# A change to a kernel

A Trainium2 kernel in raw Bass. Each change is traced through the code before it is run; then its result is given, and at the end why.

## The inputs

From the reference program:

~~~python
kernel_name = 'mk_decoder_postln_d1_seqx_r8_d7e14a'
~~~

The reference program's inputs, by name, type and shape:

~~~text
x: float32 [2, 512, 128]
ctx_1024: float32 [2, 154, 128]
L0_attn_wq: float32 [128, 128]
L0_attn_wk: float32 [128, 128]
L0_attn_wv: float32 [128, 128]
L0_attn_in_proj_w: float32 [384, 128]
L0_attn_in_proj_b: float32 [384]
L0_attn_out_w: float32 [128, 128]
L0_attn_out_b: float32 [128]
L0_xattn_Wq: float32 [128, 128]
L0_xattn_bq: float32 [128]
L0_xattn_Wk: float32 [128, 128]
L0_xattn_bk: float32 [128]
L0_xattn_Wv: float32 [128, 128]
L0_xattn_bv: float32 [128]
L0_xattn_Wo: float32 [128, 128]
L0_xattn_bo: float32 [128]
L0_ffn_wg: float32 [8, 128]
L0_ffn_w1: float32 [8, 256, 128]
L0_ffn_w3: float32 [8, 256, 128]
L0_ffn_w2: float32 [8, 128, 256]
~~~

## The kernel

This version passes the check below. Parts that the changes do not touch are left out, as marked.

~~~python
import numpy as np
import concourse.bass as bass
from concourse import mybir
# ... lines 4 to 9 stand in the diff
AX = mybir.AxisListType
B, S, D = 2, 512, 128
SC = 154
H, HD = 16, 8
G = 4
NG = H // G
# ... lines 16 to 21 stand in the diff
SCP = 160
TAIL = SC - 128
# ... lines 24 to 26 left out
NU = 2 * B * NG
W_A = {n: i for i, n in enumerate(["wq", "wk", "wv", "iq", "iqs", "ik", "iks", "iv", "ivs", "out"])}
W_X = {n: i for i, n in enumerate(["q", "qs", "k", "ks", "v", "o"])}
# ... lines 30 to 35 left out
H_ID, H_MA, H_MB, H_SEL = 0, 128, 256, 384
# ... lines 37 to 39 left out
def a_banks(u):
# ... lines 41 to 47 left out
    blocks = [(i, j) for i in range(QT) for j in range(G)]
    return [(blocks[k:k + 3], SC) for k in range(0, QT * G, 3)]
def b_banks(u):
    if unit(u)[0] == 0:
        out = [[(0, j, 0)] for j in range(G)]
        out += [[(1, j, 0), (3, j, S - 128)] for j in range(G)]
# ... lines 54 to 112 stand in the diff
            at(t + 3.5, "XT", st, b)
            if st == 0:
# ... lines 115 to 117 left out
            else:
                at(t + 4.5, "LG", b)
# ... lines 120 to 127 stand in the diff
        for f in range(FT):
            at(end + FT * b + f, "F1", b, f)
# ... lines 130 to 132 left out
        at(t + 0.1, "YT", b)
        at(t + 0.2, "LN", 2, b)
# ... lines 135 to 141 stand in the diff
def job_numbers():
    numbers, n = {}, 0
    for item in PLAN:
        if item[0] in JOBS:
# ... lines 146 to 148 left out
JOB = job_numbers()
def layer_kernel(nc, xt_d, x_d, ctxt_d, wa_d, wx_d, wg_d, bcol_d, brow_d, c32_d, c16_d, tail_d, w1_d, w3_d, w2_d, out_d):
    scr_q = nc.dram_tensor("scr_q", [2 * B, NG, PARTS, 32, S], BF16, kind="Internal").ap()
    scr_k = nc.dram_tensor("scr_k", [B, NG, PARTS, 32, S], BF16, kind="Internal").ap()
    scr_c = nc.dram_tensor("scr_c", [B, NG, PARTS, 32, SCP], BF16, kind="Internal").ap()
    ctx = ExitStack()
    with ctx:
        def sb(name, shape, dt=FP32):
            return ctx.enter_context(nc.sbuf_tensor(name, shape, dt))
        def sem(name):
            return ctx.enter_context(nc.semaphore(name))
        xT = sb("xT", [128, B, S])
        x_tok = sb("x_tok", [128, B, QT, D])
        ctxt = sb("ctxt", [128, B, SC])
        wa = sb("wa", [128, len(W_A), 128])
        wx = sb("wx", [128, len(W_X), 128])
        wg = sb("wg", [128, E])
        bcol = sb("bcol", [128, 6])
        brow = sb("brow", [128, 4, 128])
# ... lines 168 to 188 stand in the diff
        ot_sb = sb("ot_sb", [128, S])
        z = sb("z", [128, QT, D])
# ... lines 191 to 193 left out
        top = sb("top", [128, QT, 8])
        tix = sb("tix", [128, QT, 8], U32)
# ... lines 196 to 209 stand in the diff
        psB = [ctx.enter_context(nc.psum_tensor(f"psB{i}", [128, 512], FP32)) for i in range(2)]
# ... lines 211 to 217 stand in the diff
        j_done = [sem("j_done0"), sem("j_done1")]
        s_p1 = sem("s_p1")
        s_p2 = sem("s_p2")
        s_p3 = sem("s_p3")
        s_cp1 = sem("s_cp1")
        s_cp2 = sem("s_cp2")
        s_cres = sem("s_cres")
        s_cp3 = sem("s_cp3")
        s_sw = [sem(f"s_sw{i}") for i in range(7)]
        s_st = [[sem(f"s_st{a}_{g}") for g in range(NG)] for a in range(2 * B)]
        s_ck = sem("s_ck")
        s_a = sem("s_a")
        s_ar = sem("s_ar")
        s_mp = sem("s_mp")
# ... lines 232 to 237 stand in the diff
        s_rs = sem("s_rs")
        s_x = sem("s_x")
# ... lines 240 to 245 stand in the diff
        s_gg = sem("s_gg")
        s_y = sem("s_y")
        s_yT = sem("s_yT")
        s_out = sem("s_out")
        s_dve = sem("s_dve")
        s_pool = sem("s_pool")
        block = ctx.enter_context(nc.Block())
        def job_done(eng, *item):
            n = JOB[(item[0], item[1:])] + JOBS[item[0]] - 1
# ... lines 255 to 293 stand in the diff
                    sp.dma_start(qst[PARTS * HD * a:PARTS * HD * (a + 1), b, G * g:G * g + G, :],
# ... lines 295 to 301 stand in the diff
                    sp.wait_ge(s_p2, n + 1)
                    sp.wait_ge(s_p3, n + 1)
                    dst = (scr_k if w == "k" else scr_q)[b]
                    for a in range(PARTS):
                        sp.dma_start(dst[:, a, :, :], part[:, n % 2, a, :]).then_inc(s_sw[n], 16)
                elif kind == "STACK" and args[0] == 0:
                    _, b = args
                    sp.wait_ge(s_sw[2 * b], 16 * PARTS)
                    sp.wait_ge(s_sw[2 * b + 1], 16 * PARTS)
# ... lines 311 to 317 stand in the diff
                    sp.wait_ge(s_cp1, 1)
                    sp.wait_ge(s_cp2, 1)
                    sp.wait_ge(s_cp3, 1)
                    for b in range(B):
                        for a in range(PARTS):
                            sp.dma_start(scr_c[b, :, a, :, :], partc[:, a, b, :]).then_inc(s_sw[4], 16)
# ... lines 324 to 330 left out
                elif kind == "STACK":
# ... lines 332 to 338 left out
                    sp.dma_start(qst[ROWS:ROWS + PARTS, b, :, :],
                                 bass.AP(tail_d.tensor, 0, [[2 * S, PARTS], [0, H], [1, S]])).then_inc(s_sw[5 + b], 16)
                    sp.wait_ge(s_sw[5 + b], 16 * (PARTS + 1))
                    for g in range(NG):
                        q_rows(1, b, g)
                elif kind == "MT":
                    u, = args
# ... lines 346 to 356 stand in the diff
                    sp.dma_start(out_d[b].rearrange("(i p) d -> p i d", p=128), x_tok[:, b, :, :]).then_inc(s_out, 16)
            sp.wait_ge(s_out, 16 * B)
        @block.gpsimd
        def _(pool):
            steps = [0]
            def link(ins):
# ... lines 363 to 383 stand in the diff
                    if k < len(a_banks(u)) - 1:
                        continue
# ... lines 386 to 389 left out
                    link(nc.gpsimd.tensor_copy(mpart[:, p, :, 0, :], negm[:, p, :, :]))
                    link(nc.gpsimd.tensor_tensor(mres[:, p, :, :], negm[:, p, :, :], mpart[:, p, :, 0, :], ALU.subtract))
# ... lines 392 to 397 stand in the diff
                    pool.wait_ge(s_mv, n + 1)
                    link(nc.gpsimd.tensor_scalar(mv[:, :, 1], mv[:, :, 1], EPS, None, ALU.add))
                    nc.gpsimd.tensor_tensor(rstd[:, :], mv[:, :, 1], c32[:, C_POW:C_POW + QT], ALU.pow).then_inc(s_rs, 1)
        @block.tensor
        def _(pe):
            def bank(n):
                if n >= 2:
                    pe.wait_ge(j_done[n % 2], n // 2)
                return psJ[n % 2]
            for item in PLAN:
# ... lines 408 to 421 stand in the diff
                                     stop=True).then_inc(j_full, 1)
                elif kind == "VH":
# ... lines 424 to 430 stand in the diff
                        for half, w in enumerate(("iv", "ivs")):
                            last = nc.tensor.matmul(ps[:, 128 * i:128 * i + 128], ab[:, n % 2, half, 128 * i:128 * i + 128],
                                                    wa[:, W_A[w], :], start=half == 0, stop=half == 1)
                    last.then_inc(j_full, 1)
# ... lines 435 to 439 left out
                elif kind == "CV":
# ... lines 441 to 443 left out
                    for b in range(B):
                        for j in range(G):
                            last = nc.tensor.matmul(ps[32 * j:32 * j + TAIL, 128 * (B + b):128 * (B + b) + 128],
                                                    ctxt[:, b, 128:SC], wx[:, W_X["v"], :], start=True, stop=True)
                    last.then_inc(j_full, 1)
                elif kind == "A":
                    u, k = args
                    st, b, g = unit(u)
# ... lines 452 to 459 stand in the diff
                    ps = psA[n % 2]
# ... lines 461 to 467 stand in the diff
                        nb = len(blocks)
                        diag = ps[:, 0:nb * width].rearrange("p (m w) -> p m w", m=nb)[:, :, width - 128:width]
                        last = nc.tensor.matmul(diag, iden16, c16[:, H_MA:H_MA + 128].unsqueeze(1).to_broadcast([128, nb, 128]),
                                                start=False, stop=True, skip_group_check=True)
                    last.then_inc(s_a, 1)
# ... lines 473 to 480 left out
                elif kind == "B":
# ... lines 482 to 486 left out
                    if n >= 2:
                        pe.wait_ge(s_e, n - 1)
                    ps = psB[n % 2]
                    blocks = b_banks(u)[k]
# ... lines 491 to 505 stand in the diff
                    else:
                        for j in range(G):
                            h = G * g + j
                            last = nc.tensor.matmul(ps[32 * j:32 * j + 32, :], kstc[:, b, h, 128:SCP], qst[:, b, h, :],
                                                    start=True, stop=True)
                        last.then_inc(s_b, 1)
                elif kind == "PV":
                    u, kt = args
                    st, b, g = unit(u)
                    po = psO[u % 2]
                    if kt == 0:
                        if st == 0 and g == 0:
                            job_done(pe, "VH", b)
                        if st == 1 and b == 0 and g == 0:
# ... lines 520 to 530 stand in the diff
                    elif kt == 0:
                        for j in range(G):
# ... lines 533 to 579 left out
                elif kind == "WT":
# ... lines 581 to 583 left out
                    for i in range(QT):
                        last = nc.tensor.transpose(ps[0:PARTS * E, 64 * i:64 * i + 64].bitcast(BF16),
                                                   gpart[:, i, :, :].rearrange("p a e -> p (a e)"), iden16)
                    last.then_inc(j_full, 1)
                elif kind == "BC":
# ... lines 589 to 591 left out
                    nc.tensor.matmul(ps[:, :], c16[0:PARTS * E, H_SEL + 128 * e:H_SEL + 128 * e + 128], gT[:, b, :],
                                     start=True, stop=True).then_inc(j_full, 1)
# ... lines 594 to 619 stand in the diff
                    ps = bank(JOB[item])
                    pe.wait_ge(s_yT, b + 1)
                    for i in range(QT):
                        last = nc.tensor.transpose(ps[:, 128 * i:128 * i + 128], yT[:, 128 * i:128 * i + 128], ident)
                    last.then_inc(j_full, 1)
        @block.scalar
        def _(act):
            def bank(n):
                act.wait_ge(j_full, n + 1)
# ... lines 629 to 640 stand in the diff
                    job_done(act, "H", b, w)
                    nc.scalar.activation(part[:, n % 2, 1, :], rest[:, n % 2, :], ACT.Copy).then_inc(s_p2, 1)
# ... lines 643 to 664 left out
                elif kind == "B":
# ... lines 666 to 668 left out
                    if k == 0 and u >= 2:
                        act.wait_ge(s_pv, u - 1)
                    act.wait_ge(s_b, n + 1)
                    ps = psB[n % 2]
# ... lines 673 to 682 stand in the diff
                        kt, j, _ = b_banks(u)[k][0]
                        dst, src = prob_at(u, kt, j), ps[:, :]
                    nc.scalar.activation(dst, src, ACT.Exp, scale=SCALE).then_inc(s_e, 1)
# ... lines 686 to 691 left out
                elif kind == "ONT":
                    st, b = args
                    ps = bank(JOB[item])
                    if (st, b) != (0, 0):
                        job_done(act, "OP", *divmod(2 * st + b - 1, 2))
                    free(JOB[item], nc.scalar.activation(ot_sb[:, :], ps[:, :], ACT.Copy))
# ... lines 698 to 707 stand in the diff
                    act.wait_ge(s_gd, b + 1)
                    nc.scalar.activation(gsm[:, 3, :], gsm[:, 2, :], ACT.Exp).then_inc(s_ge, 1)
                elif kind == "F1":
# ... lines 711 to 720 stand in the diff
                    act.wait_ge(s_y, FT * (b + 1))
                    if b == 1:
                        job_done(act, "YT", 0)
                    nc.scalar.activation(yT, psO[b][:, :], ACT.Copy).then_inc(s_yT, 1)
        @block.vector
        def _(dve):
            steps = [0]
            def link(ins):
                steps[0] += 1
                ins.then_inc(s_dve, 1)
                dve.wait_ge(s_dve, steps[0])
            def bank(n):
                dve.wait_ge(j_full, n + 1)
                return psJ[n % 2]
            def free(n, ins):
                ins.then_inc(j_done[n % 2], 1)
            for item in PLAN:
                kind, args = item
                if kind == "U":
# ... lines 740 to 746 stand in the diff
                        dve.wait_ge(j_full, JOB[before] + 1)
                    nc.vector.tensor_tensor(ab[:, n % 2, 0, :], ps[:, :], c32[:, C_CA:C_CA + S], ALU.mult)
                    free(JOB[item], nc.vector.tensor_tensor(ab[:, n % 2, 1, :], ps[:, :], c32[:, C_SA:C_SA + S], ALU.mult))
                elif kind == "H":
# ... lines 751 to 754 left out
                    nc.vector.scalar_tensor_tensor(out=rest[:, n % 2, :], in0=ps[:, :], scalar=bcol[:, n % 2:n % 2 + 1],
                                                   in1=part[:, n % 2, 0, :], op0=ALU.add, op1=ALU.subtract).then_inc(j_done[JOB[item] % 2], 1)
                    job_done(dve, *("H", b, w))
                    dve.wait_ge(s_p2, n + 1)
                    nc.vector.tensor_tensor(part[:, n % 2, 2, :], rest[:, n % 2, :], part[:, n % 2, 1, :], ALU.subtract).then_inc(s_p3, 1)
                elif kind == "VH":
# ... lines 761 to 770 stand in the diff
                    for k, c in enumerate((C_CK, C_SK)):
                        ps = bank(n + k)
# ... lines 773 to 775 left out
                        ins = nc.vector.scalar_tensor_tensor(out=tw(rest[:, k, 0:B * SC]), in0=tw(ps[:, 0:B * SC]), scalar=bcol[:, 4 + k:5 + k],
# ... lines 777 to 867 left out
                elif kind == "GATE":
# ... lines 869 to 894 left out
                    if b > 0:
                        job_done(dve, "WT", b - 1)
                    link(nc.vector.tensor_copy(gpart[:, :, 0, :], gw[:, 0, :, :]))
# ... lines 898 to 921 stand in the diff
    i = np.arange(D // 2, dtype=f)
# ... lines 923 to 925 left out
    c32 = np.zeros((128, NC32), f)
# ... lines 927 to 942 left out
    c16 = np.zeros((128, NC16), f)
# ... lines 944 to 955 left out
def kernel(**inputs):
# ... lines 957 to 962 left out
    wa = [a["L0_attn_wq"].T, a["L0_attn_wk"].T, a["L0_attn_wv"].T,
          iq[order].T, iq[order].T[swap2], ik[order].T, ik[order].T[swap2], iv.T, iv.T[swap2], a["L0_attn_out_w"].T]
    xq, xk = a["L0_xattn_Wq"], a["L0_xattn_Wk"]
    wx = [xq[order].T, xq[swap4][order].T, xk[order].T, xk[swap4][order].T, a["L0_xattn_Wv"].T, a["L0_xattn_Wo"].T]
    bq, bk = a["L0_xattn_bq"], a["L0_xattn_bk"]
    bcol = [ib[0:D][order], ib[D:2 * D][order], bq[order], bq[swap4][order], bk[order], bk[swap4][order]]
    brow = [ib[2 * D:], a["L0_attn_out_b"], a["L0_xattn_bv"], a["L0_xattn_bo"]]
    c32, c16, tail = constants()
# ... lines 971 to 980 left out
    args = [nc.dram_tensor(k + "_dram", v.shape, mybir.dt.from_np(v.dtype), kind="ExternalInput").ap() for k, v in arrays.items()]
# ... lines 982 to 985 left out
~~~

## The check

Each version is built for the chip and then run in the instruction-level simulator with its race detector on. The run must end, and the outputs must be finite and agree with the reference within bounds. A version can fail by a data race, a semaphore race, a deadlock, NaN or inf, wrong values, a read of memory that it has not written, or a refusal by the build. The simulator fills memory that was never written with NaN and refuses most reads of bytes that still belong to an earlier tile.

## Change 1, to the kernel above

~~~diff
--- before.py
+++ after.py
@@ -4,6 +4,7 @@
 from contextlib import ExitStack
 FP32 = mybir.dt.float32
 BF16 = mybir.dt.bfloat16
+FP32R = mybir.dt.float32r
 U32 = mybir.dt.uint32
 ALU = mybir.AluOpType
 ACT = mybir.ActivationFunctionType
@@ -16,6 +17,7 @@
 QT = S // 128
 E, I = 8, 256
 FT = E * I // 128
+WC = 4
 PARTS = 3
 ROWS = PARTS * PARTS * HD
 KR = 96
@@ -54,59 +56,67 @@
         out += [[(2, j, 0), (2, j + 1, 256)] for j in range(0, G, 2)]
         return out
     return [[(0, j, 0)] for j in range(G)] + [[(1, None, 0)]]
+def masks(u, kt):
+    return 2 * QT * u + {0: 2, 1: 4, 3: 6, 2: 8}[kt]
 def a_base(u):
     return sum(len(a_banks(v)) for v in range(u))
 def b_base(u):
     return sum(len(b_banks(v)) for v in range(u))
+P = dict(second=3.0, pace=4.0, ctx=40.0, gap=8.0, stack=6.0, mt=1.5, b=8.0, bc=6.0, pv=1.0,
+         w1=65.0, w3=115.0, w2=60.0)
 def make_plan():
     items = []
     n = [0]
     def at(t, kind, *args):
         items.append((t, n[0], kind, args))
         n[0] += 1
-    t = -60.0
     for b in range(B):
-        for w in ("q", "k"):
-            at(t, "U", b, w)
-            at(t + 1, "H", b, w)
-            t += 0.5
-        t += 2
-        at(t, "SPLIT", b, "q"); at(t + 0.1, "SPLIT", b, "k")
-        at(t + 0.2, "STACK", 0, b)
-        at(t + 0.3, "U", b, "v")
-        at(t + 0.4, "VH", b)
-        t += 2
-    at(t, "CK")
-    at(t + 0.1, "STACKCK")
-    at(t + 0.2, "CV")
+        t = -20.0 if b == 0 else P["second"]
+        d = 1.0 if b == 0 else P["pace"]
+        at(t, "U", b, "q")
+        at(t + d, "U", b, "k")
+        at(t + 2 * d, "H", b, "q")
+        at(t + 3 * d, "H", b, "k")
+        at(t + 3 * d + 0.1, "SPLIT", b, "q"); at(t + 3 * d + 0.2, "SPLIT", b, "k")
+        at(t + 3 * d + 0.3, "STACK", 0, b)
+        at(t + 4 * d, "U", b, "v")
+        at(t + 5 * d, "VH", b)
+    at(-13.7, "TAIL")
+    at(P["ctx"], "CK")
+    at(P["ctx"] + 0.1, "STACKCK")
+    at(P["ctx"] + 1, "CV")
     start, bt_end, stacked = 0.0, 0.0, {}
     for u in range(NU):
         st, b, g = unit(u)
         na = len(a_banks(u))
         nb = len(b_banks(u))
         if st == 1 and g == 0:
-            start = max(start, stacked[b] + STACK_LAG)
+            start = max(start + (P["gap"] if b == 0 else 0), stacked[b] + P["stack"])
         width = max(na, nb)
         for k in range(na):
             at(start + k, "A", u, k)
-        at(start + na + MT_LAG, "MT", u)
-        bt = max(start + na + B_LAG, bt_end)
+        at(start + na + P["mt"], "MT", u)
+        bt = max(start + na + (P["b"] if st == 0 else P["bc"]), bt_end)
         bt_end = bt + width
         step = width / nb
         for k in range(nb):
             at(bt + (k + 1) * step - 0.7, "B", u, k)
         if st == 0:
-            at(bt + 5 * step + PV_LAG, "PV", u, 0)
-            at(bt + 9 * step + PV_LAG, "PV", u, 1)
-            at(bt + 9.1 * step + PV_LAG, "PV", u, 3)
-            at(bt + 10.5 * step + PV_LAG, "PV", u, 2)
+            at(bt + 4 * step, "MK", u, 0)
+            at(bt + 8 * step, "MK", u, 1)
+            at(bt + 8.1 * step, "MK", u, 3)
+            at(bt + 10 * step, "MK", u, 2)
+            at(bt + 5 * step + P["pv"], "PV", u, 0)
+            at(bt + 9 * step + P["pv"], "PV", u, 1)
+            at(bt + 9.1 * step + P["pv"], "PV", u, 3)
+            at(bt + 10.5 * step + P["pv"], "PV", u, 2)
         else:
-            at(bt + 4.5 * step + PV_LAG, "PV", u, 0)
-            at(bt + 5.5 * step + PV_LAG, "PV", u, 1)
-        at(bt + width + PV_LAG + 1.5, "POC", u)
-        at(bt + width + PV_LAG + 3, "OT", u)
+            at(bt + 4.5 * step + P["pv"], "PV", u, 0)
+            at(bt + 5.5 * step + P["pv"], "PV", u, 1)
+        at(bt + width + P["pv"] + 1.5, "POC", u)
+        at(bt + width + P["pv"] + 3, "OT", u)
         if g == NG - 1:
-            t = bt + width + PV_LAG + 4.5
+            t = bt + width + P["pv"] + 4.5
             at(t, "ONT", st, b)
             at(t + 0.7, "OP", st, b)
             at(t + 0.9, "LN", st, b)
@@ -120,8 +130,13 @@
                 at(t + 5.2, "GATE", b)
                 at(t + 7.5, "WT", b)
         if u == NU - 1:
-            end = bt + width + PV_LAG + 2
+            end = bt + width + P["pv"] + 2
         start += width
+    at(P["w2"], "W2")
+    for c in range(2 * WC):
+        t = (P["w1"] if c < WC else P["w3"]) + 6 * (c % WC)
+        at(t - 5, "WD", c)
+        at(t, "WS", c)
     for b in range(B):
         for e in range(E):
             at(end + FT * b + 2 * e - 1.6, "BC", b, e)
@@ -135,7 +150,6 @@
         at(t + 0.3, "OUT", b)
     items.sort(key=lambda x: (x[0], x[1]))
     return [(kind, args) for _, _, kind, args in items]
-MT_LAG, B_LAG, PV_LAG, STACK_LAG = 1.5, 8.0, 1.0, 6.0
 PLAN = make_plan()
 JOBS = {"U": 1, "H": 1, "VH": 1, "CK": 2, "CV": 1, "MT": 1, "OT": 1, "ONT": 1, "OP": 1, "XT": 1,
         "CQ": 2, "LG": 1, "WT": 1, "BC": 1, "YT": 1}
@@ -168,21 +182,42 @@
         c32 = sb("c32", [128, NC32])
         c16 = sb("c16", [128, NC16], BF16)
         qst = sb("qst", [KR, B, H, S], BF16)
-        arena = sb("arena", [128, B, H, S], BF16)
-        kst = arena[0:KR, :, :, :]
+        kst = []
+        wparts = []
+        for b in range(B):
+            early = nc.sbuf_tensor(f"kst{b}", [KR, H, S], BF16)
+            kst.append(early.__enter__())
+            early.__exit__(None, None, None)
+            wparts.append([sb(f"w{2 * b + 1}{p}", [128, FT * 128], FP32R) for p in ("high", "low")])
         kstc = sb("kstc", [KR, B, H, SCP], BF16)
-        ab = sb("ab", [128, 2, 2, S])
+        early = nc.sbuf_tensor("ab", [128, 2, 2, S], FP32)
+        ab = early.__enter__()
+        early.__exit__(None, None, None)
+        x_high = sb("x_high", [128, B, S], FP32R)
+        x_low = sb("x_low", [128, B, S], FP32R)
         part = sb("part", [128, 2, PARTS, S], BF16)
         rest = sb("rest", [128, 2, S])
         partc = sb("partc", [128, PARTS, B, SCP], BF16)
-        v_sb = sb("v_sb", [128, B, QT, H, 32])
+        early = nc.sbuf_tensor("v0", [128, QT, H, 32], FP32)
+        v_sb = [early.__enter__()]
+        early.__exit__(None, None, None)
+        w2 = sb("w2", [128, FT * 128])
+        v_sb.append(sb("v1", [128, QT, H, 32]))
         vc_sb = sb("vc_sb", [128, B, H, 32])
         vblk = sb("vblk", [128, B, NG, G, 32])
         negm = sb("negm", [128, 2, QT, G])
         mres = sb("mres", [128, 2, QT, G])
         mpart = sb("mpart", [128, 2, QT, PARTS, G], BF16)
         mrow = sb("mrow", [PARTS * G, 2, S], BF16)
-        prob = sb("prob", [128, 2, G * (QT * (QT + 1) // 2) * 128])
+        prob = sb("prob", [128, 2, 5 * S])
+        early = nc.sbuf_tensor("prob_more", [128, 2, 5 * S], FP32)
+        prob_more = early.__enter__()
+        early.__exit__(None, None, None)
+        silu = sb("silu", [128, 2, S])
+        gated = sb("gated", [128, 2, S])
+        wbc = sb("wbc", [128, 2, S])
+        hid = sb("hid", [128, 4, S])
+        stage = sb("stage", [128, FT * 128 // WC])
         po_sb = sb("po_sb", [128, 2, S])
         rec = sb("rec", [128, 2, QT, G])
         onorm = sb("onorm", [128, QT, D])
@@ -196,14 +231,8 @@
         gsm = sb("gsm", [128, 6, QT])
         gw = sb("gw", [128, 3, QT, E])
         gpart = sb("gpart", [128, QT, PARTS, E], BF16)
-        gT = sb("gT", [PARTS * E, B, S], BF16)
-        w1 = arena[:, 0, 0:8, :].rearrange("p a b -> p (a b)").bitcast(FP32)
-        w3 = arena[:, 0, 8:16, :].rearrange("p a b -> p (a b)").bitcast(FP32)
-        w2 = arena[:, 1, 0:8, :].rearrange("p a b -> p (a b)").bitcast(FP32)
-        xg = prob[:, 0, 0:2 * S].rearrange("p (a t) -> p a t", a=2)
-        silu = prob[:, 0, 2 * S:4 * S].rearrange("p (a t) -> p a t", a=2)
-        gate = prob[:, 1, 0:4 * S].rearrange("p (a t) -> p a t", a=4)
-        yT = prob[:, 1, 4 * S:5 * S]
+        gT = part[0:PARTS * E, 0, 0:B, :]
+        yT = ot_sb[:, :]
         ident = c32[:, C_ID:C_ID + 128]
         iden16 = c16[:, H_ID:H_ID + 128]
         psA = [ctx.enter_context(nc.psum_tensor(f"psA{i}", [128, 512], FP32)) for i in range(2)]
@@ -211,7 +240,11 @@
         psO = [ctx.enter_context(nc.psum_tensor(f"psO{i}", [128, 512], FP32)) for i in range(2)]
         psJ = [ctx.enter_context(nc.psum_tensor(f"psJ{i}", [128, 512], FP32)) for i in range(2)]
         s_in = [sem(f"s_in{i}") for i in range(4)]
-        s_tail = sem("s_tail")
+        s_iq = sem("s_iq")
+        s_turn = sem("s_turn")
+        s_row = sem("s_row")
+        s_x1 = sem("s_x1")
+        s_tail = [sem(f"s_tail{i}") for i in range(B + 1)]
         s_zero = sem("s_zero")
         s_xb = sem("s_xb")
         j_full = sem("j_full")
@@ -232,6 +265,7 @@
         s_mr = [sem("s_mr0"), sem("s_mr1")]
         s_b = sem("s_b")
         s_e = sem("s_e")
+        s_mk = sem("s_mk")
         s_pv = sem("s_pv")
         s_po = sem("s_po")
         s_mv = sem("s_mv")
@@ -240,6 +274,11 @@
         s_gd = sem("s_gd")
         s_ge = sem("s_ge")
         s_gw = sem("s_gw")
+        s_w2 = sem("s_w2")
+        s_wh = sem("s_wh")
+        s_wl = sem("s_wl")
+        s_xh = sem("s_xh")
+        s_sg = sem("s_sg")
         s_h1 = sem("s_h1")
         s_h3 = sem("s_h3")
         s_si = sem("s_si")
@@ -255,39 +294,36 @@
             eng.wait_ge(j_done[n % 2], n // 2 + 1)
         def wait_stacks(eng, st, b, g):
             eng.wait_ge(s_st[2 * st + b][g], 16 * (6 if st == 0 else 3))
-            if st == 1:
+            if st == 0:
+                eng.wait_ge(s_tail[b], 16 * 4)
+            else:
                 eng.wait_ge(s_ck, 16 * B * PARTS)
+                eng.wait_ge(s_tail[B], 16 * 2 * B)
         def prob_at(u, kt, j):
             if unit(u)[0] == 0:
-                base = j * 1280 + [0, 512, 1024, 896][kt]
-                return prob[:, u % 2, base:base + S - 128 * kt]
+                half = (prob, prob_more)[j // 2]
+                base = j % 2 * 1280 + [0, 512, 1024, 896][kt]
+                return half[:, u % 2, base:base + S - 128 * kt]
             n = j if kt == 0 else G
             return prob[:, u % 2, n * S:(n + 1) * S]
         @block.sync
         def _(sp):
-            sp.dma_start(xT[:, :, :], xt_d).then_inc(s_in[0], 16)
-            sp.dma_start(wa[:, 0:7, :], wa_d[:, 0:7, :]).then_inc(s_in[0], 16)
-            sp.dma_start(c32[:, 0:2 * S], c32_d[:, 0:2 * S]).then_inc(s_in[0], 16)
-            sp.dma_start(bcol[:, :], bcol_d).then_inc(s_in[0], 16)
-            for b in range(B):
+            def tails(b):
                 for h in range(0, H, 8):
                     sp.dma_start(qst[ROWS:KR, b, h:h + 8, :],
-                                 bass.AP(tail_d.tensor, 0, [[2 * S, KR - ROWS], [0, 8], [1, S]])).then_inc(s_tail, 16)
-                    sp.dma_start(kst[ROWS:KR, b, h:h + 8, :],
-                                 bass.AP(tail_d.tensor, S, [[2 * S, KR - ROWS], [0, 8], [1, S]])).then_inc(s_tail, 16)
-            sp.dma_start(wa[:, 7:10, :], wa_d[:, 7:10, :]).then_inc(s_in[1], 16)
-            sp.dma_start(ctxt[:, :, :], ctxt_d).then_inc(s_in[1], 16)
-            sp.dma_start(wx[:, :, :], wx_d).then_inc(s_in[1], 16)
-            sp.dma_start(wg[:, :], wg_d).then_inc(s_in[1], 16)
-            sp.dma_start(c32[:, 2 * S:], c32_d[:, 2 * S:]).then_inc(s_in[1], 16)
-            sp.dma_start(c16[:, :], c16_d).then_inc(s_in[1], 16)
-            sp.dma_start(brow[:, :, :], bass.AP(brow_d.tensor, 0, [[0, 128], [1, 512]])).then_inc(s_in[1], 16)
-            sp.dma_start(x_tok[:, :, :, :], x_d.rearrange("b (i p) d -> p b i d", p=128)).then_inc(s_in[3], 16)
-            for b in range(B):
+                                 bass.AP(tail_d.tensor, 0, [[2 * S, KR - ROWS], [0, 8], [1, S]])).then_inc(s_tail[b], 16)
+                    sp.dma_start(kst[b][ROWS:KR, h:h + 8, :],
+                                 bass.AP(tail_d.tensor, S, [[2 * S, KR - ROWS], [0, 8], [1, S]])).then_inc(s_tail[b], 16)
+            sp.dma_start(xT[:, 0, :], xt_d[:, 0, :]).then_inc(s_in[0], 16)
+            sp.dma_start(wa[:, 0:3, :], wa_d[:, 0:3, :]).then_inc(s_in[0], 16)
+            sp.dma_start(wa[:, 3:7, :], wa_d[:, 3:7, :]).then_inc(s_iq, 16)
+            tails(0)
+            sp.dma_start(xT[:, 1, :], xt_d[:, 1, :]).then_inc(s_x1, 16)
+            def tails_c(b):
                 for h in range(0, H, 8):
                     sp.dma_start(kstc[ROWS:KR, b, h:h + 8, :],
                                  bass.AP(tail_d.tensor, (KR - ROWS) * 2 * S, [[SCP, KR - ROWS], [0, 8], [1, SCP]])
-                                 ).then_inc(s_tail, 16)
+                                 ).then_inc(s_tail[B], 16)
             def q_rows(st, b, g):
                 for a in range(PARTS):
                     off = (((2 * st + b) * NG + g) * PARTS + a) * 32 * S
@@ -295,7 +331,11 @@
                                  bass.AP(scr_q.tensor, off, [[0, PARTS], [G * S, HD], [1, G * S]])
                                  ).then_inc(s_st[2 * st + b][g], 16)
             for kind, args in PLAN:
-                if kind == "SPLIT":
+                if kind == "TAIL":
+                    tails(1)
+                    for b in range(B):
+                        tails_c(b)
+                elif kind == "SPLIT":
                     b, w = args
                     n = 2 * b + (w == "k")
                     sp.wait_ge(s_p1, n + 1)
@@ -311,7 +351,7 @@
                     for g in range(NG):
                         q_rows(0, b, g)
                         for a in range(PARTS):
-                            sp.dma_start(kst[PARTS * HD * a:PARTS * HD * (a + 1), b, G * g:G * g + G, :],
+                            sp.dma_start(kst[b][PARTS * HD * a:PARTS * HD * (a + 1), G * g:G * g + G, :],
                                          bass.AP(scr_k.tensor, (b * NG + g) * PARTS * 32 * S, [[G * S, PARTS * HD], [1, G * S]])
                                          ).then_inc(s_st[b][g], 16)
                 elif kind == "STACKCK":
@@ -346,11 +386,15 @@
                     st, b, g = unit(u)
                     job_done(sp, "MT", u)
                     sp.dma_start(qst[ROWS:ROWS + PARTS, b, G * g:G * g + G, :], mrow[:, u % 2, :]).then_inc(s_mr[u % 2], 16)
-                    if u == NG * B + 1:
-                        sp.wait_ge(s_e, b_base(2 * NG))
-                        sp.dma_start(w1, w1_d).then_inc(s_in[2], 16)
-                        sp.dma_start(w3, w3_d).then_inc(s_in[2], 16)
-                        sp.dma_start(w2, w2_d).then_inc(s_in[2], 16)
+                elif kind == "WD":
+                    c, = args
+                    if c > 0:
+                        sp.wait_ge(s_wl, c)
+                    cols = slice(c % WC * (FT * 128 // WC), (c % WC + 1) * (FT * 128 // WC))
+                    sp.dma_start(stage[:, :], (w1_d, w3_d)[c // WC][:, cols]).then_inc(s_in[2], 16)
+                elif kind == "W2":
+                    sp.wait_ge(s_pv, NG)
+                    sp.dma_start(w2[:, :], w2_d).then_inc(s_w2, 16)
                 elif kind == "OUT":
                     b, = args
                     sp.wait_ge(s_x, 4 + b + 1)
@@ -363,21 +407,24 @@
                 steps[0] += 1
                 ins.then_inc(s_pool, 1)
                 pool.wait_ge(s_pool, steps[0])
+            pool.dma_start(brow[:, :, :], bass.AP(brow_d.tensor, 0, [[0, 128], [1, 512]])).then_inc(s_row, 16)
+            pool.dma_start(x_tok[:, :, :, :], x_d.rearrange("b (i p) d -> p b i d", p=128)).then_inc(s_in[3], 16)
             link(nc.gpsimd.memset(partc[:, :, :, :], 0.0))
-            link(nc.gpsimd.memset(v_sb[:, 0, :, :, :], 0.0))
-            nc.gpsimd.memset(v_sb[:, 0, :, :, HD:HD + 1], 1.0).then_inc(s_zero, 1)
+            link(nc.gpsimd.memset(v_sb[0][:, :, :, :], 0.0))
+            nc.gpsimd.memset(v_sb[0][:, :, :, HD:HD + 1], 1.0).then_inc(s_zero, 1)
             pool.wait_ge(s_in[3], 16)
-            pool.wait_ge(s_in[1], 16 * 7)
+            pool.wait_ge(s_row, 16)
             nc.gpsimd.tensor_tensor(x_tok[:, :, :, :].rearrange("p b i d -> p (b i) d"),
                                     x_tok[:, :, :, :].rearrange("p b i d -> p (b i) d"),
                                     brow[:, 1:2, :].to_broadcast([128, B * QT, D]), ALU.add).then_inc(s_xb, 1)
-            link(nc.gpsimd.memset(v_sb[:, 1, :, :, :], 0.0))
-            nc.gpsimd.memset(v_sb[:, 1, :, :, HD:HD + 1], 1.0).then_inc(s_zero, 1)
+            link(nc.gpsimd.memset(v_sb[1][:, :, :, :], 0.0))
+            nc.gpsimd.memset(v_sb[1][:, :, :, HD:HD + 1], 1.0).then_inc(s_zero, 1)
             link(nc.gpsimd.memset(vc_sb[:, :, :, :], 0.0))
             nc.gpsimd.memset(vc_sb[:, :, :, HD:HD + 1], 1.0).then_inc(s_zero, 1)
             link(nc.gpsimd.memset(vblk[:, :, :, :, :], 0.0))
             for j in range(G):
                 nc.gpsimd.memset(vblk[32 * j:32 * j + TAIL, :, :, j, HD:HD + 1], 1.0).then_inc(s_zero, 1)
+                pool.wait_ge(s_zero, 3 + j + 1)
             for kind, args in PLAN:
                 if kind == "A":
                     u, k = args
@@ -392,6 +439,30 @@
                     link(nc.gpsimd.tensor_copy(mpart[:, p, :, 1, :], mres[:, p, :, :]))
                     nc.gpsimd.tensor_tensor(mpart[:, p, :, 2, :], mres[:, p, :, :], mpart[:, p, :, 1, :],
                                             ALU.subtract).then_inc(s_mp, 1)
+                elif kind == "MK":
+                    u, kt = args
+                    need = {0: 4, 1: 8, 3: 8, 2: 10}[kt]
+                    pool.wait_ge(s_e, b_base(u) + need)
+                    base = [0, 512, 1024, 896][kt]
+                    for half in (prob, prob_more):
+                        diag = half[:, u % 2, :].rearrange("p (j c) -> p j c", j=2)[:, :, base:base + 128]
+                        nc.gpsimd.affine_select(out=diag, in_=diag, pattern=[[0, 2], [1, 128]], compare_op=ALU.is_ge, fill=0.0,
+                                                base=0, channel_multiplier=-1).then_inc(s_mk, 1)
+                elif kind == "WS":
+                    c, = args
+                    cols = slice(c % WC * (FT * 128 // WC), (c % WC + 1) * (FT * 128 // WC))
+                    pool.wait_ge(s_wh, c + 1)
+                    nc.gpsimd.tensor_tensor(wparts[c // WC][1][:, cols], stage[:, :], wparts[c // WC][0][:, cols].bitcast(FP32),
+                                            ALU.subtract).then_inc(s_wl, 1)
+                elif kind == "F1":
+                    b, f = args
+                    n = FT * b + f
+                    pool.wait_ge(s_si, n + 1)
+                    job_done(pool, "BC", b, f // 2)
+                    if n >= 2:
+                        pool.wait_ge(s_gg, n - 1)
+                    nc.gpsimd.tensor_tensor(gated[:, n % 2, :], silu[:, n % 2, :], wbc[:, (E * b + f // 2) % 2, :],
+                                            ALU.mult).then_inc(s_sg, 1)
                 elif kind == "LN":
                     st, b = args
                     n = 2 * st + b
@@ -408,14 +479,19 @@
                 kind, args = item
                 if kind == "U":
                     b, w = args
-                    if b == 0 and w == "q":
-                        pe.wait_ge(s_in[0], 16 * 4)
+                    if w == "q":
+                        if b == 0:
+                            pe.wait_ge(s_in[0], 16 * 2)
+                        else:
+                            pe.wait_ge(s_x1, 16)
                     ps = bank(JOB[item])
                     nc.tensor.matmul(ps[:, :], wa[:, W_A["w" + w], :], xT[:, b, :], start=True, stop=True).then_inc(j_full, 1)
                 elif kind == "H":
                     b, w = args
                     n = 3 * b + (w == "k")
                     ps = bank(JOB[item])
+                    if n == 0:
+                        pe.wait_ge(s_iq, 16 * 2)
                     job_done(pe, "U", b, w)
                     nc.tensor.matmul(ps[:, :], wa[:, W_A["i" + w], :], ab[:, n % 2, 0, :], start=True, stop=False)
                     nc.tensor.matmul(ps[:, :], wa[:, W_A["i" + w + "s"], :], ab[:, n % 2, 1, :], start=False,
@@ -424,7 +500,7 @@
                     b, = args
                     n = 3 * b + 2
                     if b == 0:
-                        pe.wait_ge(s_in[1], 16 * 7)
+                        pe.wait_ge(s_in[1], 16 * 6)
                     ps = bank(JOB[item])
                     job_done(pe, "U", b, "v")
                     for i in range(QT):
@@ -452,8 +528,7 @@
                     if k == 0:
                         wait_stacks(pe, st, b, g)
                         if u == 0:
-                            pe.wait_ge(s_in[1], 16 * 7)
-                            pe.wait_ge(s_tail, 16 * 12)
+                            pe.wait_ge(s_in[1], 16 * 6)
                     n = a_base(u) + k
                     if n >= 2:
                         pe.wait_ge(s_ar, n - 1)
@@ -461,7 +536,7 @@
                     blocks, width = a_banks(u)[k]
                     for m, (i, j) in enumerate(blocks):
                         h = G * g + j
-                        keys = kst[:, b, h, 0:width] if st == 0 else kstc[:, b, h, 0:SC]
+                        keys = kst[b][:, h, 0:width] if st == 0 else kstc[:, b, h, 0:SC]
                         last = nc.tensor.matmul(ps[:, m * width:(m + 1) * width], qst[:, b, h, 128 * i:128 * i + 128], keys,
                                                 start=m == 0, stop=st == 1 and m == len(blocks) - 1, skip_group_check=True)
                     if st == 0:
@@ -491,15 +566,10 @@
                     if st == 0:
                         for m, (kt, j, c) in enumerate(blocks):
                             h = G * g + j
-                            nc.tensor.matmul(ps[:, c:c + S - 128 * kt], kst[:, b, h, 128 * kt:128 * kt + 128],
-                                             qst[:, b, h, 128 * kt:S], start=m == 0, stop=False, skip_group_check=True)
-                        if len(blocks) == 1:
-                            diag, mask = ps[:, 0:128], c16[:, H_MB:H_MB + 128]
-                        else:
-                            step = blocks[1][2]
-                            diag = bass.AP(ps[:, :].tensor, 0, [[512, 128], [step, 2], [1, 128]])
-                            mask = c16[:, H_MB:H_MB + 128].unsqueeze(1).to_broadcast([128, 2, 128])
-                        nc.tensor.matmul(diag, iden16, mask, start=False, stop=True, skip_group_check=True).then_inc(s_b, 1)
+                            last = nc.tensor.matmul(ps[:, c:c + S - 128 * kt], kst[b][:, h, 128 * kt:128 * kt + 128],
+                                                    qst[:, b, h, 128 * kt:S], start=m == 0, stop=m == len(blocks) - 1,
+                                                    skip_group_check=True)
+                        last.then_inc(s_b, 1)
                     elif blocks[0][0] == 0:
                         h = G * g + blocks[0][1]
                         nc.tensor.matmul(ps[:, :], kstc[:, b, h, 0:128], qst[:, b, h, :], start=True, stop=True).then_inc(s_b, 1)
@@ -520,11 +590,13 @@
                             job_done(pe, "CV")
                         if u >= 2:
                             pe.wait_ge(s_po, u - 1)
-                    need = {0: 4, 1: 8, 3: 8, 2: 10}[kt] if st == 0 else 4 + kt
-                    pe.wait_ge(s_e, b_base(u) + need)
+                    if st == 0:
+                        pe.wait_ge(s_mk, masks(u, kt))
+                    else:
+                        pe.wait_ge(s_e, b_base(u) + 4 + kt)
                     if st == 0:
                         for j in range(G):
-                            last = nc.tensor.matmul(po[32 * j:32 * j + 32, 128 * kt:S], v_sb[:, b, kt, G * g + j, :],
+                            last = nc.tensor.matmul(po[32 * j:32 * j + 32, 128 * kt:S], v_sb[b][:, kt, G * g + j, :],
                                                     prob_at(u, kt, j), start=kt == 0, stop=kt == 2, skip_group_check=True)
                         if kt == 2:
                             last.then_inc(s_pv, 1)
@@ -594,26 +666,29 @@
                 elif kind == "F1":
                     b, f = args
                     n = FT * b + f
+                    cols = slice(128 * f, 128 * f + 128)
                     if n == 0:
-                        pe.wait_ge(s_in[2], 16 * 3)
+                        pe.wait_ge(s_wl, 2 * WC)
                     if n < 2:
                         pe.wait_ge(s_ar, a_base(NU))
                         pe.wait_ge(s_e, b_base(NU))
-                    else:
-                        pe.wait_ge(s_si, n - 1)
-                    nc.tensor.matmul(psA[n % 2][:, :], w1[:, 128 * f:128 * f + 128], xT[:, b, :], start=True, stop=True).then_inc(s_h1, 1)
-                    if n >= 2:
-                        pe.wait_ge(s_gg, n - 1)
-                    job_done(pe, "BC", b, f // 2)
-                    nc.tensor.matmul(psB[n % 2][:, :], w3[:, 128 * f:128 * f + 128], xg[:, (E * b + f // 2) % 2, :], start=True,
-                                     stop=True).then_inc(s_h3, 1)
+                    if f == 0:
+                        job_done(pe, "XT", 1, b)
+                    for w, ps, done in ((0, psA, s_h1), (1, psB, s_h3)):
+                        if n >= 2:
+                            pe.wait_ge((s_si, s_gg)[w], n - 1)
+                        high, low = wparts[w]
+                        nc.tensor.matmul(ps[n % 2][:, :], high[:, cols], x_high[:, b, :], start=True, stop=False)
+                        nc.tensor.matmul(ps[n % 2][:, :], high[:, cols], x_low[:, b, :], start=False, stop=False)
+                        nc.tensor.matmul(ps[n % 2][:, :], low[:, cols], x_high[:, b, :], start=False, stop=True).then_inc(done, 1)
                 elif kind == "F2":
                     b, f = args
                     n = FT * b + f
                     if f == 0:
                         pe.wait_ge(s_po, NU)
+                        pe.wait_ge(s_w2, 16)
                     pe.wait_ge(s_gg, n + 1)
-                    nc.tensor.matmul(psO[b][:, :], w2[:, 128 * f:128 * f + 128], gate[:, n % 4, :], start=f == 0,
+                    nc.tensor.matmul(psO[b][:, :], w2[:, 128 * f:128 * f + 128], hid[:, n % 4, :], start=f == 0,
                                      stop=f == FT - 1).then_inc(s_y, 1)
                 elif kind == "YT":
                     b, = args
@@ -629,12 +704,22 @@
                 return psJ[n % 2]
             def free(n, ins):
                 ins.then_inc(j_done[n % 2], 1)
+            act.dma_start(c32[:, 0:2 * S], c32_d[:, 0:2 * S]).then_inc(s_turn, 16)
+            act.dma_start(bcol[:, :], bcol_d).then_inc(s_iq, 16)
+            act.dma_start(wa[:, 7:10, :], wa_d[:, 7:10, :]).then_inc(s_in[1], 16)
+            act.dma_start(c16[:, :], c16_d).then_inc(s_in[1], 16)
+            act.dma_start(ctxt[:, :, :], ctxt_d).then_inc(s_in[1], 16)
+            act.dma_start(wx[:, :, :], wx_d).then_inc(s_in[1], 16)
+            act.dma_start(wg[:, :], wg_d).then_inc(s_in[1], 16)
+            act.dma_start(c32[:, 2 * S:], c32_d[:, 2 * S:]).then_inc(s_in[1], 16)
             for item in PLAN:
                 kind, args = item
                 if kind == "H":
                     b, w = args
                     n = 2 * b + (w == "k")
                     ps = bank(JOB[item])
+                    if n == 0:
+                        act.wait_ge(s_iq, 16 * 2)
                     if n >= 2:
                         act.wait_ge(s_sw[n - 2], 16 * PARTS)
                     nc.scalar.activation(part[:, n % 2, 0, :], ps[:, :], ACT.Identity, bias=bcol[:, n % 2:n % 2 + 1]).then_inc(s_p1, 1)
@@ -673,10 +758,12 @@
                     if st == 0:
                         kt, j, _ = b_banks(u)[k][0]
                         if kt == 2:
-                            dst = prob[:, u % 2, 1280 * j:1280 * (j + 2)].rearrange("p (j c) -> p j c", j=2)[:, :, 1024:1280]
+                            half = (prob, prob_more)[j // 2]
+                            dst = half[:, u % 2, :].rearrange("p (j c) -> p j c", j=2)[:, :, 1024:1280]
                             src = ps[:, :].rearrange("p (j c) -> p j c", j=2)
                         elif kt == 1:
-                            dst, src = prob[:, u % 2, 1280 * j + 512:1280 * j + 1024], ps[:, :]
+                            half, c = (prob, prob_more)[j // 2], j % 2 * 1280
+                            dst, src = half[:, u % 2, c + 512:c + 1024], ps[:, :]
                         else:
                             dst, src = prob_at(u, 0, j), ps[:, :]
                     else:
@@ -698,10 +785,31 @@
                 elif kind == "XT":
                     st, b = args
                     ps = bank(JOB[item])
-                    free(JOB[item], nc.scalar.activation(xT[:, b, :], ps[:, :], ACT.Copy))
+                    if st == 1:
+                        nc.scalar.activation(xT[:, b, :], ps[:, :], ACT.Copy)
+                        nc.scalar.activation(x_high[:, b, :], ps[:, :], ACT.Copy).then_inc(s_xh, 1)
+                    else:
+                        free(JOB[item], nc.scalar.activation(xT[:, b, :], ps[:, :], ACT.Copy))
+                elif kind == "WS":
+                    c, = args
+                    cols = slice(c % WC * (FT * 128 // WC), (c % WC + 1) * (FT * 128 // WC))
+                    act.wait_ge(s_in[2], 16 * (c + 1))
+                    act.wait_ge(s_e, b_base(NG * (c // WC + 1)))
+                    nc.scalar.activation(wparts[c // WC][0][:, cols], stage[:, :], ACT.Copy).then_inc(s_wh, 1)
+                elif kind == "BC":
+                    b, e = args
+                    n = E * b + e
+                    if n == 0:
+                        act.wait_ge(s_pv, B * NG)
+                    if n >= 2:
+                        act.wait_ge(s_sg, 2 * (n - 1))
+                    ps = bank(JOB[item])
+                    free(JOB[item], nc.scalar.activation(wbc[:, n % 2, :], ps[:, :], ACT.Copy))
                 elif kind == "WT":
                     b, = args
                     ps = bank(JOB[item])
+                    if b == 0:
+                        act.wait_ge(s_sw[6], 16 * (PARTS + 1))
                     free(JOB[item], nc.scalar.activation(gT[:, b, :], ps[0:PARTS * E, 0:256].bitcast(BF16), ACT.Copy))
                 elif kind == "GATE":
                     b, = args
@@ -711,10 +819,8 @@
                     b, f = args
                     n = FT * b + f
                     act.wait_ge(s_h1, n + 1)
-                    if n == 0:
-                        act.wait_ge(s_pv, NU)
                     if n >= 2:
-                        act.wait_ge(s_gg, n - 1)
+                        act.wait_ge(s_sg, n - 1)
                     nc.scalar.activation(silu[:, n % 2, :], psA[n % 2][:, :], ACT.Silu).then_inc(s_si, 1)
                 elif kind == "YE":
                     b, = args
@@ -740,7 +846,7 @@
                     b, w = args
                     n = 3 * b + "qkv".index(w)
                     if n == 0:
-                        dve.wait_ge(s_in[0], 16 * 4)
+                        dve.wait_ge(s_turn, 16)
                     ps = bank(JOB[item])
                     if n >= 2:
                         before = [i for i in PLAN if i[0] in ("H", "VH")][n - 2]
@@ -761,10 +867,10 @@
                     b, = args
                     ps = bank(JOB[item])
                     dve.wait_ge(s_zero, b + 1)
-                    dve.wait_ge(s_in[1], 16 * 7)
+                    dve.wait_ge(s_row, 16)
                     tiles = lambda x: x.rearrange("p (i h d) -> p i h d", i=QT, h=H)
                     bias = brow[:, 0, :].rearrange("p (h d) -> p h d", h=H).unsqueeze(1).to_broadcast([128, QT, H, HD])
-                    free(JOB[item], nc.vector.tensor_tensor(v_sb[:, b, :, :, 0:HD], tiles(ps[:, :]), bias, ALU.add))
+                    free(JOB[item], nc.vector.tensor_tensor(v_sb[b][:, :, :, 0:HD], tiles(ps[:, :]), bias, ALU.add))
                 elif kind == "CK":
                     n = JOB[item]
                     tw = lambda x: x.rearrange("p (b t) -> p b t", b=B)
@@ -898,24 +1004,19 @@
                     link(nc.vector.tensor_tensor(gw[:, 2, :, :], gw[:, 0, :, :], gpart[:, :, 0, :], ALU.subtract))
                     link(nc.vector.tensor_copy(gpart[:, :, 1, :], gw[:, 2, :, :]))
                     nc.vector.tensor_tensor(gpart[:, :, 2, :], gw[:, 2, :, :], gpart[:, :, 1, :], ALU.subtract).then_inc(s_gw, 1)
-                elif kind == "BC":
-                    b, e = args
-                    n = E * b + e
-                    ps = bank(JOB[item])
-                    if n == 0:
-                        dve.wait_ge(s_pv, NU)
-                    if n >= 2:
-                        dve.wait_ge(s_h3, 2 * (n - 1))
-                    ins = nc.vector.tensor_tensor(xg[:, n % 2, :], ps[:, :], xT[:, b, :], ALU.mult)
-                    free(JOB[item], ins)
+                elif kind == "XT" and args[0] == 1:
+                    _, b = args
+                    dve.wait_ge(s_xh, b + 1)
+                    ps = bank(JOB[item])
+                    free(JOB[item], nc.vector.tensor_tensor(x_low[:, b, :], ps[:, :], x_high[:, b, :].bitcast(FP32), ALU.subtract))
                 elif kind == "F1":
                     b, f = args
                     n = FT * b + f
-                    dve.wait_ge(s_si, n + 1)
+                    dve.wait_ge(s_sg, n + 1)
                     dve.wait_ge(s_h3, n + 1)
                     if n >= 4:
                         dve.wait_ge(s_y, n - 3)
-                    nc.vector.tensor_tensor(gate[:, n % 4, :], psB[n % 2][:, :], silu[:, n % 2, :], ALU.mult).then_inc(s_gg, 1)
+                    nc.vector.tensor_tensor(hid[:, n % 4, :], psB[n % 2][:, :], gated[:, n % 2, :], ALU.mult).then_inc(s_gg, 1)
 _ATTN_Q = [8 * (4 * (p // 32) + p % 4) + p % 32 // 4 for p in range(128)]
 def constants():
     f = np.float32
~~~

### Trace

1. Hunks in order.
 - FP32R, WC = 4 and `masks(u, kt)` are new; the plan is rewritten with kinds TAIL, MK, W2, WD, WS.
 - SBUF: `kst` becomes two early-freed tensors overlaid by `w1high/w1low` and `w3high/w3low`. `ab` is overlaid by `x_high`/`x_low` and later tensors, `v0` by `w2`, and `prob_more` by `silu, gated, wbc, hid, stage`. `gT` aliases `part`, and `yT` aliases `ot_sb`.
 - Semaphores: s_iq, s_turn, s_row, s_x1, s_tail list, s_mk, s_w2, s_wh, s_wl, s_xh, s_sg.
 - Sync: loads are split, with WD and W2 added. Pool: DMAs, MK, WS, F1. PE: F1 uses three float32r matmuls for each of w1 and w3, and the mask matmul of B is gone. ACT: loads, XT split, WS, BC. DVE: XT low part, F1.

2. Overlay sizes per partition. `kst{b}` is 16*512*2 = 16384 bytes; each w part is 2048*4 = 8192, two make 16384, an exact cover. `ab` is 2*2*512*4 = 8192; x_high and x_low are 4096 each, exact. `v0` is 4*16*32*4 = 8192 and w2 is 8192, exact. `prob_more` is 2*2560*4 = 20480; silu, gated and wbc take 4096 each (12288), hid takes 8192 (to 20480), so `stage` (512*4 = 2048) lies past `prob_more`. Thus stage overlays nothing. Total space: the old arena was 32768, and kst now has the same; ab is the same; v_sb 16384 the same; prob was 2*5120*4 = 40960, now 20480+20480; stage adds 2048; gT (2 KiB) goes. Growth is about zero.

3. Start-up loads. s_in[0] gets 2 increments of 16 (xT half, wa 0:3); PE waits 32. s_iq gets wa 3:7 and bcol: 32, waited by PE and ACT at H n = 0. s_turn gets c32[:, 0:2S], waited by DVE at U n = 0. s_in[1] counts wa 7:10, c16, ctxt, wx, wg, c32 rest: 6, waited at 96. s_row gets brow. s_in[3] gets x_tok. DVE `H` reads bcol: its bank wait j_full follows PE's H, which waited s_iq 32, so the order is transitive. C_CA and C_SA at c32[:, 0:2S] are covered by s_turn. Counts agree.

4. Other readers of brow, which left s_in[1]. DVE VH waits s_row. Pool waits s_row. CV and OP read brow rows 2, 3 on DVE after VH in program order. Other readers of c32's tail (C_CK, C_SK in CK on DVE; C_POW on Pool; ident on PE): formerly Pool waited `s_in[1], 16 * 7` before the loop, covering c32's C_POW. Now Pool waits only s_in[3] and s_row. Is C_POW still ordered? Pool's LN waits s_mv from DVE, which follows OP on PE, which follows PE's VH wait of s_in[1] 96; transitively ordered. DVE formerly waited s_in[1] in VH; now DVE CK reads C_CK after its bank wait j_full from PE's CK, which follows PE's VH(0) in PE order (VH(0) at t = -15, CK at 40), so ordered. ident and iden16 on PE follow VH too. DVE's bcol columns 4, 5 are ordered as well. GATE and others on DVE stand later. Closed.

5. Pool memset order: does s_zero remain sound? Increments: v0, v1, vc, then four vblk. The added `pool.wait_ge(s_zero, 3 + j + 1)` serialises them. The final total is 7, as before. The first three: v0's ones has no wait after it, and then v1's ones could complete before v0's? `link(memset v1)` comes between and waits s_pool; the Trainium skill says Pool cores are not ordered between instructions, but an instruction completes when all eight cores are done, and the link waits for a later instruction's completion on every core, each core running its share in order. DVE's wait `s_zero, b + 1` then holds. v_sb[0]'s memset precedes its ones with a link, as before.

6. The plan's order across engines. All engines walk one PLAN. For b = 0: U q -20, U k -19, H q -18, H k -17, SPLIT -16.9/-16.8, STACK -16.7, U v -16, VH -15. TAIL -13.7. For b = 1: start 3, pace 4: U q 3, U k 7, H q 11, H k 15, SPLIT 15.1, STACK 15.3, U v 19, VH 23. The bank numbering by JOB follows PLAN order. MT(u) etc. are interleaved.

7. DVE U with n >= 2 waits on the PE read of ab slot n % 2: `before = [H, VH in PLAN][n-2]`. The list order is H q0, H k0, VH0, H q1, H k1, VH1; n = 2 (v, 0) waits H q0; n = 3 (q, 1) waits H k0; n = 4 waits VH0; n = 5 waits H q1. Slots n%2: 2→0 used by U q0 and H q0. Matches. `dve.wait_ge(j_full, JOB[before] + 1)` is met since PE posts in order. H q0 comes before U v0 in PLAN. OK.

8. Deadlock over psJ banks: `bank(n)` on PE waits j_done[n%2] >= n//2, i.e. job n-2 freed. U q, U k, then H q waits U q's free, and `job_done(pe, "U", b, w)`. H's free is the DVE one (`then_inc(j_done...)`), which is preceded by ACT's part write s_p1. All engines take the same order, so a cycle would need an engine waiting for a later plan item. ACT's H for b = 1 waits `s_sw[n-2], 48` (SP's SPLIT at -16.9), earlier. Fine.

9. A units of u = 0 start at 0; na = ceil(16/3) = 6 banks? `blocks` is cut by 3 for the cross form; the st = 0 count is in left-out lines. B has 4+4+2 = 10 banks for st = 0 and 5 for st = 1. `unit(u)` is left out; `stacked[b]` is used when st == 1 and g == 0, so order is self 0, self 1, cross 0, cross 1 or similar: `job_done(act, "OP", *divmod(2*st+b-1, 2))` and `if st == 1 and b == 0 and g == 0: job_done CV` agree, and Pool's LN uses n = 2*st+b.  NG = 4, NU = 16. Self units are u = 0..7, b = u // 4. The old code's `b_base(2 * NG)` for "all self B done" confirms it.

10. kst overlay. WS chunk c on ACT writes `wparts[c // WC][0]` after `act.wait_ge(s_e, b_base(NG * (c // WC + 1)))`: c < 4 waits s_e >= b_base(4), all exps of units 0..3, which follow all B matmuls reading kst[0]. A matmuls of kst[0] for u < 4: A(u) runs before B(u) in PLAN and on PE in order; matmuls complete in program order by the Trainium skill, so s_b's semaphore on B implies A reads done. Good for high. `low` is written by Pool after s_wh, transitively after. The kst[0] DMA writers (tails, stack) are waited by PE's wait_stacks. Closed. w3 over kst[1]: waits b_base(8). Likewise.

11. Plan position of WS: could the ACT wait be on a later exp of its own queue? ACT executes WS in PLAN order; w1 = 65 + 6c, w3 = 115. If exps of units 0..3 stand after t = 65 in PLAN, ACT would deadlock on itself. Work out start times. The A count for st = 0: a_banks has row tiles i of width 128*(i+1); blocks per tile row j in G of 4. Widths 128, 256, 384, 512: banks hold 4, 2, 1, 1 blocks: 1 + 2 + 4 + 4 = 11, although diag uses nb blocks of `width`. So na about 11, nb = 10, width 11. Unit u starts at 11u: unit 3 starts 33; bt = max(33+11+8 = 52, bt_end). For u = 0 bt = 19, bt_end 30; u = 1 start 11, bt 30; u = 2: 41; u = 3: 52, its last B at 52+11-0.7 = 62.3. WS(0) at 65 > 62.3. Units 4..7: bt = 63, 74, 85, 96, end 107; the last B at 106.3; w3 = 115. Clear. With na = 10 all is earlier. W2 at 60 on SP: waits s_pv >= 4, posted by PE PV kt = 2 of u = 3 at bt+10.5*1.1+1 = 64.55, after 60 in PLAN, though SP is a different queue. Does something that PE needs before that sit after W2 on SP? SP items after 60 include the MT(u) DMAs of the running units. MT(u) at start+na+1.5: u = 3: 33+12.5 = 45.5; u = 4: 57.5; u = 5: 68.5 is after. PE PV(3,2) at 64.55 comes before B(5), whose bt is 74; PE's earlier needs: A(5) at 55..66 does not need mrow. B(4) from 63 needs s_mr of MT(4) at 57.5 on SP, before 60. So no cycle. WD(0) at 60 (tie order after or before W2) also is in SP; stage is free. WD(c) waits s_wl >= c, from Pool's WS(c-1). WD(1) at 66 waits WS(0) at 65 on ACT/Pool, which needs s_e for u < 4, all before 65. Pool WS(0) at 65 needs only s_wh. WD c = 4 at 110 waits s_wl 4, WS(3) at 83. fine. WD(7) at 128, WS(7) at 133.

12. Does SP MT or OUT delay cause trouble? WD(1) at 66 precedes MT(5) at 68.5; WD(1) needs ACT to reach WS(0) at 65, with PLAN items before 65 not needing MT(5). All waits refer to items earlier in PLAN, so progress by induction, with W2 the exception checked. MK: PV waits on MK in Pool; MK(u,2) at bt+11, PV(u,2) at bt+12.55. MK(u,kt) waits s_e for B items: kt = 0 needs 4 exps, B k = 3 at bt+4*1.1-0.7 = bt+3.7, MK at bt+4.4. kt = 1 needs 8: B k = 7 at bt+8.1, MK at bt+8.8. kt = 2: need 10, bt+10.3, MK bt+11. All after. Pool may hold MK in front of an A item: Pool's A waits for s_ar presumably, items earlier in plan. Good.

13. MK order against `masks`. masks(u, kt) = 8u + {0:2, 1:4, 3:6, 2:8}. MK order in PLAN is 0, 1, 3, 2, with two increments each: 8u+2, +4, +6, +8. But s_mk is incremented by consecutive Pool instructions without waits between: PV kt = 0 waits 8u+2. Could a later increment meet it? Each instruction completes when all cores are done, and the cores run in order, so the k-th completion implies the earlier ones. The increments of one engine's compute instructions arrive in order. Next unit: MK(u+1,0) at bt_end+4.4 versus MK(u,2) at bt_end; ordered. The memset waits added in step 5 hint a care about Pool increments, yet these target the same semaphore from one engine; PE's s_b and ACT's s_e have the same shape. Closed.

14. affine_select: view `half[:, u%2, :]` 2560 columns into j = 2, c = 1280, columns base..base+128; kt = 2 base 1024, kt = 3 base 896: kt = 1 is 512..895 (S-128 = 384), kt = 3 896..1023, kt = 2 1024..1279. Matches prob_at. Partition is the key row, free is the query; keep when query - key >= 0: `[1,128]`, channel_multiplier -1. Correct causal mask. GpSimd on SBUF, legal. Unmasked exps: scores minus max over masked rows could overflow for later keys? exp of (s - max) for future keys within the diagonal tile may be large but finite unless the difference times SCALE exceeds 88; fill replaces the finite value. SCALE 1/sqrt(8)-like, scores modest.

15. prob reuse: exp of unit u+2 into prob slot waits `s_pv, u+1`, PV done after MK; fine. prob in cross units: n*S up to 5*512 = 2560, fits prob. Pool MK reads of slot u are before PV. `prob_more` is unused by cross units.

16. Overlay of prob_more by silu, gated, wbc, hid. prob_more last read by PV of u = 7. ACT BC n = 0 waits s_pv >= 8. wbc is written then. silu by ACT F1, after BC(0,0) in ACT order: BC at end-1.6, F1 at end. gated: Pool F1 after s_si. hid: DVE after s_sg. All chained. wbc reuse: ACT waits s_sg >= 2(n-1) at n >= 2: slot n-2 is read by F1 items up to 2(n-2)+1, count 2(n-1). Right. silu reuse: s_sg >= n-1 covers Pool read of n-2. gated: Pool waits s_gg >= n-1. hid: s_y >= n-3. psA reuse: PE waits s_si n-1; psB waits s_gg n-1. Good. BC e = n at end+2n-1.6 needs s_sg 2(n-1), F1 index 2n-3 at end+2n-3: earlier. Good.

17. BC on PE reads gT and waits for WT. gT = part[0:24, 0, 0:2, :]; ACT WT writes after s_sw[6] >= 64. Who used part slot 0? SPLIT n = 0, 2 (q). CK/CQ? The left-out code may use `rest` and `part` for CQ: s_sw[5+b] stores for cross q. s_sw[6] 16*(PARTS+1) means all DMAs of part for CQ b = 1 plus the tail. WT(0) stands in PLAN after XT(1,0) and cross b = 0 end; CQ(1) comes after self b = 1, before cross b = 0? CQ(1) starts after self 1 end ~107+; STACK(1,1) accordingly; cross 0 spans start 88+8.. ; cross runs 4 units of about 6 each. start after u = 7 is 88, +8 = 96 or stacked[0]+6; cross 0 b = 0 starts 96, units of width 6 (16/3 → 6): starts 96, 102, 108, 114; bt = max(96+6+bc 6 = 108, 107); bt's end 132. STACK(1,1) follows t = 96+11+1+4.5 = 112.5 plus about 5, so 118. WT(0) at 132+1+4.5+7.5 = 145. SP's STACK(1) before that. No deadlock.

18. yT = ot_sb: used in ONT (ACT) and read by PE OP. ACT YE writes yT after s_y; OP(1,1) reads: ACT YE b = 0 follows OP(1,1) only if ordered: s_y at 16 requires F1/F2 and PE in order; OP(1,1) at t+0.7 in PLAN with end = bt+width+3 and t = bt+width+1+4.5 = bt+width+5.5. So F1(0,0) at end is before OP(1,1) in PLAN: ONT(1,1) at bt+width+5.5 while F1 b = 0 runs end..end+16. YE b = 0 after F1/F2 of 16, later than OP. PE's F2(0,15) is after OP on PE queue, so s_y 16 implies OP read. Good. F2 of b = 0 on psO[0] waits s_po NU, and POC(15) at bt+width+2.5, before.

19. F1 with f == 0: job_done(pe, "XT", 1, b). For b = 1, XT(1,1) at t+3.5 = end+6, F1(1,0) at end+16. Good. x_low's writer frees the bank: XT free count is one increment by DVE (ACT posts s_xh only). ACT's two activations read the same psJ as DVE; DVE waits s_xh, so no bank conflict: the first activation (xT) is before the second on ACT, in order FIFO; s_xh on the second. Readers of xT after XT(1): LG on PE at t+4.5 waits XT job presumably by job_done: DVE free implies s_xh, which implies ACT's second activation completed, hence the first in ACT's in-order pipeline. Is completion of the first transitively implied? Strict FIFO. x_high overlays ab: ab's last reader is PE VH(1), whose completion was long before via j_full. DVE U writes likewise.

20. x_high is [128,B,S] float32r written by ACT activation: rounding done by ACT on write. Low matches: DVE subtract of ps and x_high.bitcast(FP32), output FP32R. float32r matmul with both operands FP32R, legal in mixed pairs, 512 columns. wparts low written on Pool as FP32R output from FP32 inputs. Whether Pool tensor_tensor and the builder accept it, the Trainium skill does not say; float32r is read as float32. GpSimd inputs `stage` and bitcast are SBUF. Error is low*low, tiny.

21. Precision of gate: silu(h1)*wbc*(h3), with the gate factor moved from xg to after; h3 linear in x, so equal. 

22. w2 DMA over v0: v0 readers are PV for b = 0 u 0..3; s_pv >= 4. Its Pool memset and DVE VH(0) writer precede. F2 waits s_w2. Closed. WD's stage reuse: s_wl c implies Pool read and, via s_wh, ACT read of stage c-1. s_in[2] wait 16*(c+1): WD c is issued only after s_wl c, so increments do not overlap. Closed.

23. s_tail[b]: each tails(b) posts 4 DMAs of 16 = 64, waited `16*4`. tails_c: 2 per b, total 4 = `16*2*B`. STACK(1) writes qst[ROWS:ROWS+PARTS]: needs tails; s_tail waited transitively through PE. MT DMA of mrow to qst rows ROWS.. for unit u: ordered after tails(b) by PE's A waits. Stack q rows for b = 1: separate rows. tails for kst (b=1) at -13.7 on SP after STACK(0,0): no earlier tenant. qst tails: SP's MT job_done(MT,u) follows. Closed.

24. SP STACKCK at 40.1 waits s_cp1..3, from CK at 40. CK frees `rest`/partc; CK's `rest` use against H(1) n: H b = 1 at 11..15, before CK; unchanged in order from the old plan. CV after VH(1) at 23. STACKCK sits before MT(3) at 45.5; fine. CV's DVE wait for vc zero etc. unchanged. DVE VH(1) waits s_zero 2.

25. Weigh: no fault is found. The riskiest access is ACT's high-weight write over kst, closed by `act.wait_ge(s_e, b_base(NG * (c // WC + 1)))`. Next are Pool's writes of FP32R and diagonal `affine_select`, whose acceptance by the builder rests on unseen rules. A pass is the forecast, with the residue on builder refusal or a race in left-out lines.

Verdict before the run: it passes the check (chance of passing: 72 in 100).

### Result

The version passed the check.

## Why change 1 passed

A near version failed with a data race:

~~~text
RaceCondition: Serialization hazard (Pool instruction with Q7 core 0 writing SBUF partitions 32-47 then Pool instruction with Q7 core 2 writing SBUF partitions 32-47): the earlier instruction is Pool instruction #18 and engine Pool is only synchronized with Pool instructions through #16 when the current instruction issues; two Q7 cores both reading, or both writing, the same 16 SBUF partitions at the same time can corrupt data and hang the Pool engine (seen on trn2 hardware). Make the Pool engine wait for the earlier instruction's completion before it issues the current one.
Earlier instruction:
[cut]
~~~

From that version to this one:

~~~diff
--- before.py
+++ after.py
@@ -425,4 +425,5 @@
             for j in range(G):
                 nc.gpsimd.memset(vblk[32 * j:32 * j + TAIL, :, :, j, HD:HD + 1], 1.0).then_inc(s_zero, 1)
+                pool.wait_ge(s_zero, 3 + j + 1)
             for kind, args in PLAN:
                 if kind == "A":
~~~

The place most easily broken is the start of the Pool queue. `nc.gpsimd.memset(vblk[32 * j:32 * j + TAIL, ...], 1.0)` starts at partition 32*j. The message gives the deciding rule: two Q7 cores must not write, or read, the same 16 partitions at once. With the Q7 cores counted from the operand's start partition, at j = 1 core 0 writes partitions 32-47, while an instruction starting at partition 0 uses core 2 there. The code keeps them apart with `pool.wait_ge(s_zero, 3 + j + 1)`: the waits reach 4, 5, 6, 7, so each memset is complete before the next Pool instruction.

Without that line the near version was synchronised only through #16, likely the linked zeroing of `vblk`; #18 is then the j = 1 memset. The later instruction is not printed; likely it is the first full-width Pool operation of an "A" item, such as the copy into `mpart`.

The first kernel had the same unwaited memsets and passed. Its plan put "CV" before every "A". Likely a DVE wait on `s_zero` there, in left-out lines, ordered Pool's later work indirectly. This change moves "CV" to `P["ctx"] + 1`, 41, behind the first "A" at 0, so that order is lost and the direct wait is needed.

On a chip. No chip run of this version is shown, and a pass in the simulator leaves that open.

The trace in hindsight. The forecast was right. Step 5 decided the relevant place: it saw that the added wait "serialises them", but treated it as a matter of `s_zero` counts and never set the 32*j start against full-width core shares, nor asked which order the moved "CV" had removed.

Step 11 is false in "u = 4: 57.5; u = 5: 68.5": the starts 44 and 55 plus 12.5 give 56.5 and 67.5. Its conclusion stands, since 56.5 is before 60 and 67.5 after 66. Step 12 repeats the false 68.5, and 66 still precedes 67.5. Step 1 is false where it lists `stage` among the tensors over `prob_more` and puts "later tensors" over `ab`: by the sizes in step 2, `stage` lies past `prob_more`, and `x_high` and `x_low` cover `ab` exactly.

Steps 4, 9, 12, 17 and 19 leaned on left-out lines. The pass settles, in the simulator, step 20's doubt on float32r writes by Pool and step 25's doubt on `affine_select`.

To carry over. When a plan is reordered, check Pool instructions starting at a non-zero partition against later full-width Pool instructions: the cores sharing 16 partitions differ, so where both write or both read them, a completion wait, direct or through another engine, or an explicit drain must still stand between them.
